# A change to a kernel

A Trainium2 kernel in raw Bass. Each change is traced through the code before it is run; then its result is given, and at the end why.

## The inputs

From the reference program:

~~~python
kernel_name = 'mk_seq_postln_d1_jaxref_r8_4de9b0'
~~~

The reference program's inputs, by name, type and shape:

~~~text
L0_attn_x: float32 [8, 512, 128]
L0_attn_w_qkv: float32 [3072, 128]
L0_attn_w_out: float32 [128, 1024]
L0_attn_b_out: float32 [128]
L0_attn_ln_g: float32 [64]
L0_attn_ln_b: float32 [64]
L0_attn_w1: float32 [16, 64]
L0_attn_b1: float32 [16]
L0_attn_w2: float32 [1, 16]
L0_attn_b2: float32 [1]
L0_ffn_g1: float32 [128]
L0_ffn_Wq: float32 [128, 128]
L0_ffn_Wdkv: float32 [128, 64]
L0_ffn_Wuk: float32 [64, 128]
L0_ffn_Wuv: float32 [64, 128]
L0_ffn_Wo: float32 [128, 128]
L0_ffn_g2: float32 [128]
L0_ffn_gate_w: float32 [128, 8]
L0_ffn_w1: float32 [8, 128, 256]
L0_ffn_w2: float32 [8, 256, 128]
~~~

## The kernel

This version passes the check below. Parts that the changes do not touch are left out, as marked.

~~~python
from contextlib import ExitStack
import numpy as np
import concourse.bass as bass
from concourse import mybir
ALU = mybir.AluOpType
ACT = mybir.ActivationFunctionType
AX = mybir.AxisListType.X
F32 = mybir.dt.float32
F32R = mybir.dt.float32r
BF16 = mybir.dt.bfloat16
NEG_MAX = float(np.finfo(np.float32).min)
ds = bass.ds
B, T, D = 8, 512, 128
P = 128
C = T // P
NC = B * C
H, DH = 16, 64
INNER = H * DH
NI = INNER // P
TOPK = 32
HB = P // TOPK
NH = B // HB
GH = 16
GR0 = 32
LN_EPS = 1e-5
RMS_EPS = 1e-6
MH, MD = 16, 8
LAT = 64
NG = MH // 4
R = 32
SHIFT = 3 * MD
NE, EH = 8, 256
BIG = -1e30
class Chain:
    def __init__(self, eng, sem):
        self.eng, self.sem, self.n, self.base = eng, sem, 0, 0
    def __call__(self, ins):
        self.n += 1
        ins.then_inc(self.sem, 1)
        self.eng.wait_ge(self.sem, self.base + self.n)
def head_at(k):
    return 2 * (k % (H // 2)) + k // (H // 2)
def gated_attention(nc, keep, x, xT, wqkvT, woutT, b_out, ln_g, ln_b, w1gT, b1g, w2gT, b2g):
    X, ident, SR, delta = keep["X"], keep["ident"], keep["SR"], keep["delta"]
    ctx = ExitStack()
    with ctx:
        def sb(name, shape, dt=F32):
            return ctx.enter_context(nc.sbuf_tensor(name, shape, dt))
        def sem(name):
            return ctx.enter_context(nc.semaphore(name))
        XT = sb("XT", [P, B * T])
        WQKV = sb("WQKV", [P, 3 * INNER])
        WOUT = sb("WOUT", [P, NI, D])
        room = sb("room", [P, 8, T])
        Fc, sq, var, hid = (room[:, 2 * i:2 * i + 2, :] for i in range(4))
        wsum = sb("wsum", [P, DH])
        wmean = sb("wmean", [P, 2])
        Wc = sb("Wc", [P, DH])
        w1raw = sb("w1raw", [P, 64])
        w1g = sb("w1g", [P, 64])
# ... lines 61 to 84 left out
        GR = sb("GR", [P, NC, 2 * TOPK + 1])
        Xg = sb("Xg", [P, B * TOPK])
        Xc = sb("Xc", [P, B * TOPK])
        xm = sb("xm", [P, B])
        QK = XT[:, :].rearrange("p (i t) -> p i t", t=B * TOPK)
        V = sb("V", [P, NH, INNER])
        S0 = Fc.rearrange("p n (h t) -> p n h t", t=TOPK)
        mx = sb("mx", [P, NH, 6, H])
        BD = sb("BD", [P, H, P])
        BDT = room[:, 4:8, :].rearrange("p k (q t) -> p (k q) t", t=P)
        OT = sq.rearrange("p k (q t) -> p (k q) t", t=P)
        vmT = sb("vmT", [P, NI, B])
        base = sb("base", [B, D])
        base_all = sb("base_all", [P, B, D])
        bank = [ctx.enter_context(nc.psum_tensor(f"a{i}", [P, 512], F32)) for i in range(8)]
# ... lines 100 to 110 left out
        s_ps, s_sb, s_shift, s_exp, em, bd_ready, bdT_ps, bdT_sb, o_ps, o_sb, dl_ps, dl_sb = (
            sem(n) for n in ("s_ps", "s_sb", "s_shift", "s_exp", "em", "bd_ready", "bdT_ps", "bdT_sb", "o_ps", "o_sb",
                             "dl_ps", "dl_sb"))
        ld_next = sem("ld_next")
        wqk_ps, w1_scaled, w1_high = sem("wqk_ps"), sem("w1_scaled"), sem("w1_high")
        dve_own, pool_own, act_own = sem("dve_own"), sem("pool_own"), sem("act_own")
        block = ctx.enter_context(nc.Block())
        @block.sync
        def _(sp):
            sp.dma_start(WQKV[:, 0:INNER], wqkvT[:, 0:INNER]).then_inc(ld_wq, 16)
            sp.dma_start(gcol[0:DH, :], ln_g).then_inc(ld_gate, 16)
            sp.dma_start(gcol[DH:P, :], ln_g).then_inc(ld_gate, 16)
            sp.dma_start(bcol[0:DH, :], ln_b).then_inc(ld_gate, 16)
            sp.dma_start(bcol[DH:P, :], ln_b).then_inc(ld_gate, 16)
            sp.dma_start(b2col[:, :], b2g).then_inc(ld_gate, 16)
            sp.wait_ge(zeroed, 1)
            for k in range(2):
                sp.dma_start(w1raw[DH * k:DH * k + DH, GR0 * k:GR0 * k + GH], w1gT).then_inc(ld_zero, 16)
                for r in range(2):
                    rows = slice(64 * r + GR0 * k, 64 * r + GR0 * k + GH)
                    sp.dma_start(b1col[rows, :], b1g).then_inc(ld_zero, 16)
                    sp.dma_start(w2col[rows, :], w2gT).then_inc(ld_zero, 16)
            for j in range(4):
                sp.dma_start(XT[:, 2 * T * j:2 * T * (j + 1)], xT[:, 2 * T * j:2 * T * (j + 1)]).then_inc(ld_xT[j], 16)
# ... lines 135 to 139 left out
                sp.dma_start(tile, src).then_inc(ld_next, 16)
            sp.wait_ge(ld_next, 16 * len(keep["loads"]))
        @block.gpsimd
        def _(pool):
            own = Chain(pool, pool_own)
            own(pool.memset(w1raw[:, :], 0.0))
            own(pool.memset(b1col[:, :], 0.0))
            pool.memset(w2col[:, :], 0.0).then_inc(zeroed, 1)
            pool.wait_ge(zeroed, 1)
            own(pool.memset(ident[:, :], 0.0))
            own(pool.memset(ones64[:, :], 0.0))
            own(pool.memset(w2sel[:, :, :], 0.0))
            own(pool.memset(selb[:, :, :], 0.0))
            own(pool.memset(selh[:, :, :], 1.0))
            own(pool.memset(ones8[:, :], 1.0))
            own(pool.memset(ones512[:, :], 1.0))
            own(pool.memset(keep["mhalf"][:, :], -0.5))
            own(pool.memset(keep["tri"][:, :, :], 1.0))
            own(pool.memset(ones64[0:DH, 0:GH], 1.0 / DH))
            own(pool.memset(ones64[DH:P, GR0:GR0 + GH], 1.0 / DH))
            own(pool.affine_select(out=ident[:, :], in_=ident[:, :], compare_op=ALU.not_equal, fill=1.0, base=0,
                               pattern=[[-1, P]], channel_multiplier=1))
            own(pool.affine_select(out=selb[:, :, :], in_=selb[:, :, :], compare_op=ALU.not_equal, fill=1.0, base=0,
                               pattern=[[-1, B], [0, P]], channel_multiplier=1))
            own(pool.affine_select(out=selh[:, :, :], in_=selh[:, :, :], compare_op=ALU.is_ge, fill=0.0, base=0,
                                   pattern=[[1, NH * P]], channel_multiplier=-TOPK))
            own(pool.affine_select(out=selh[:, :, :], in_=selh[:, :, :], compare_op=ALU.is_ge, fill=0.0,
                               base=TOPK - 1, pattern=[[-1, NH * P]], channel_multiplier=TOPK))
            own(pool.iota(iota32[:, :], pattern=[[1, TOPK]], base=0, channel_multiplier=0,
                      allow_small_or_imprecise_dtypes=True))
            for a in range(HB):
                own(pool.iota(rcol[TOPK * a:TOPK * (a + 1), :], pattern=[[0, 1]], base=0, channel_multiplier=1,
                          allow_small_or_imprecise_dtypes=True))
            own(pool.affine_select(out=keep["tri"][:, :, :], in_=keep["tri"][:, :, :], compare_op=ALU.is_gt, fill=0.0,
                               base=0, pattern=[[1, NE], [-1, NE]], channel_multiplier=0))
            pool.memset(BD[:, :, :], 0.0).then_inc(consts, 1)
            pool.wait_ge(consts, 1)
            own(pool.memset(keep["identb"][:, :], 0.0))
            own(pool.memset(keep["maskb"][:, :], 0.0))
            own(pool.affine_select(out=keep["identb"][:, :], in_=keep["identb"][:, :], compare_op=ALU.not_equal,
                               fill=1.0, base=0, pattern=[[-1, P]], channel_multiplier=1))
            for at in (0, T - P):
                tri = keep["maskb"][:, at:at + P]
                own(pool.affine_select(out=tri, in_=tri, compare_op=ALU.is_ge, fill=BIG, base=0, pattern=[[-1, P]],
                                       channel_multiplier=1))
            pool.wait_ge(wc_ready, 2)
            own(pool.memset(keep["qs"][:, :, :, :, :].bitcast(F32), 0.0))
            own(pool.memset(keep["ks"][:, :, :, :, :].bitcast(F32), 0.0))
            own(pool.memset(keep["ks"][:, :, :, :, SHIFT:SHIFT + 2].bitcast(F32), 1.0))
            pool.wait_ge(gr_ready, 1)
            own(pool.memset(keep["va"][:, :, :, :], 0.0))
            own(pool.memset(keep["va"][:, :, :, MD:MD + 1], 1.0))
            pool.wait_ge(w1_high, 1)
            own(pool.tensor_tensor(keep["w1l"][:, :, :], keep["w1raw"], keep["w1h"][:, :, :].bitcast(F32),
                                   ALU.subtract))
            pool.wait_ge(ld_x, 16)
            pool.wait_ge(base_sb, 2)
            for b in range(B):
                ts = slice(C * b, C * b + C)
                own(pool.tensor_tensor(X[:, ts, :], X[:, ts, :],
                                       base_all[:, b, :].unsqueeze(1).broadcast_to([P, C, D]), ALU.add))
        @block.tensor
        def _(pe):
            mm = nc.tensor.matmul
            pe.wait_ge(ld_gate, 16 * 5)
            pe.wait_ge(ld_zero, 16 * 10)
            for r in range(2):
                last = mm(bank[7][64 * r:64 * r + 64, 0:1], w1raw[:, :], bcol[:, :], start=True, stop=True)
            last.then_inc(cb_ps, 1)
            pe.wait_ge(wc_ready, 1)
            pe.wait_ge(consts, 1)
            def features(j):
                pe.wait_ge(ld_xT[j], 16)
                if j >= 2:
                    pe.wait_ge(f_sb, 2 * (j - 1))
                for k in range(2):
                    b = 2 * j + k
                    last = mm(bank[j % 2][DH * k:DH * k + DH, :], Wc[:, :], XT[:, T * b:T * b + T],
                              start=True, stop=True)
                last.then_inc(f_ps, 1)
            features(0)
            for j in range(B // 2):
                if j + 1 < B // 2:
                    features(j + 1)
                pe.wait_ge(f_sb, 2 * j + 2)
                i, rows = j // 2, slice(64 * (j % 2), 64 * (j % 2) + 64)
                mm(bank[2 + i][rows, :], w1g[:, :], Fc[:, j % 2, :], start=True, stop=True)
                if j == 2:
                    pe.wait_ge(wc_ready, 2)
                mm(bank[6 + i][rows, :], ones64[:, :], sq[:, j % 2, :], start=True, stop=True).then_inc(g_ps, 1)
            for i in range(NH):
                pe.wait_ge(gelu, i + 1)
                last = mm(bank[0][0:B, :], w2sel[:, i, :], hid[:, i, :], start=(i == 0), stop=(i == NH - 1))
            last.then_inc(sc_ps, 1)
            pe.wait_ge(ld_next, 16 * len(keep["loads"]))
            mm(bank[5][:, 0:2 * D], keep["wd"][:, :], keep["wu"][:, :, :], start=True, stop=True).then_inc(wqk_ps, 1)
            pe.wait_ge(slot_ready, 1)
            pe.wait_ge(sig, 1)
            for c in range(C):
                nc.tensor.transpose(bank[1][:, B * c:B * c + B], slot[:, P * c:P * c + P], ident[0:B, 0:B])
                last = nc.tensor.transpose(bank[1][:, 64 + B * c:64 + B * c + B], gv[:, P * c:P * c + P],
                                           ident[0:B, 0:B])
            last.then_inc(slotT_ps, 1)
            for n in range(NH):
                last = mm(bank[2 + n][:, :], selh[:, n, :], slot[:, :], start=True, stop=True)
            last.then_inc(sr_ps, 1)
            pe.wait_ge(ld_x, 16)
            pe.wait_ge(gr_ready, 1)
            pe.wait_ge(w1_scaled, 1)
            for b in range(B):
                o = (2 * TOPK + 1) * (b % HB)
                for c in range(C):
                    last = mm(bank[4 + b // HB][:, o:o + 2 * TOPK + 1], X[:, C * b + c, :], GR[:, C * b + c, :],
                              start=(c == 0), stop=(c == C - 1))
            last.then_inc(xs_ps, 1)
            pe.wait_ge(xs_sb, 1)
            pe.wait_ge(ld_w, 48)
            pe.wait_ge(sr_sb, 1)
            for i in range(NI):
                if i >= 4:
                    pe.wait_ge(q_sb, i - 3)
                for k in range(2):
                    n = 2 * i + k
                    last = mm(bank[i % 4][:, 256 * k:256 * k + 256], WQKV[:, P * n:P * n + P], Xg[:, :],
                              start=True, stop=True)
                last.then_inc(qk_ps, 1)
            for n in range(NH):
                for k in range(2):
                    if n == 1:
                        pe.wait_ge(v_sb, k + 1)
                    mm(bank[6 + k][:, :], Xc[:, P * n:P * n + P],
                       WQKV[:, 2 * INNER + 512 * k:2 * INNER + 512 * k + 512], start=True, stop=True).then_inc(v_ps, 1)
            for i in range(NI):
                last = mm(bank[4][:, B * i:B * i + B], WQKV[:, 2 * INNER + P * i:2 * INNER + P * i + P], xm[:, :],
                          start=True, stop=True)
            last.then_inc(vm_ps, 1)
            pe.wait_ge(vm_sb, 1)
            for i in range(NI):
                mm(bank[5][0:B, 0:D], vmT[:, i, :], WOUT[:, i, :], start=(i == 0), stop=False)
            mm(bank[5][0:B, 0:D], ones8[:, :], bout[:, :], start=False, stop=True).then_inc(base_ps, 1)
            pe.wait_ge(base_sb, 1)
            for b in range(B):
                last = mm(bank[4 + b // 4][:, D * (b % 4):D * (b % 4) + D], selb[:, b, :], base[:, :],
                          start=True, stop=True)
            last.then_inc(base_ps, 1)
            pe.wait_ge(q_sb, NI // 2)
            pe.wait_ge(k_sb, NI // 2)
            pe.wait_ge(v_sb, 4)
            pe.wait_ge(base_sb, 2)
            for n in range(NH):
                for q in range(4):
                    for k in range(4):
                        h = head_at(4 * q + k)
                        rows = slice(DH * (h % 2), DH * (h % 2) + DH)
                        last = mm(bank[4 * n + q][:, P * k:P * k + P], QK[rows, h // 2, P * n:P * n + P],
                                  QK[rows, NI + h // 2, P * n:P * n + P], start=True, stop=True)
                last.then_inc(s_ps, 1)
            for n in range(NH):
                pe.wait_ge(bd_ready, n + 1)
                for q in range(4):
                    for k in range(4):
                        last = nc.tensor.transpose(bank[4 * n + q][:, P * k:P * k + P], BD[:, 4 * q + k, :],
                                                   ident[:, :])
                    last.then_inc(bdT_ps, 1)
                pe.wait_ge(bdT_sb, 4 * n + 4)
                for k in range(H):
                    h = head_at(k)
                    i = h // 2
                    rows = slice(DH * (h % 2), DH * (h % 2) + DH)
                    last = mm(bank[4 * n + i // 4][rows, P * (i % 4):P * (i % 4) + P], V[:, n, DH * h:DH * h + DH],
                              BDT[:, k, :], start=True, stop=True)
                last.then_inc(o_ps, 1)
                pe.wait_ge(o_sb, 2 * n + 2)
                for i in range(NI):
                    last = mm(bank[4 * n + 2][:, 0:D], OT[:, i, :], WOUT[:, i, :], start=(i == 0),
                              stop=(i == NI - 1))
                last.then_inc(dl_ps, 1)
        @block.scalar
        def _(act):
            A = nc.scalar.activation
            own = Chain(act, act_own)
            for j in range(B // 2):
                act.wait_ge(f_ps, j + 1)
                if j >= 2:
                    act.wait_ge(g_ps, j - 1)
                A(Fc[:, j % 2, :], bank[j % 2][:, :], ACT.Copy).then_inc(f_sb, 1)
                A(sq[:, j % 2, :], bank[j % 2][:, :], ACT.Square).then_inc(f_sb, 1)
            for i in range(NH):
                act.wait_ge(g_used, i + 1)
                A(var[:, i, :], var[:, i, :], ACT.Sqrt).then_inc(std_ready, 1)
            for i in range(NH):
                act.wait_ge(hpre, i + 1)
                A(hid[:, i, :], hid[:, i, :], ACT.Gelu, bias=cbias[:, :]).then_inc(gelu, 1)
            act.wait_ge(sc_sb, 1)
            A(gv[:, :], scores[:, :], ACT.Sigmoid).then_inc(sig, 1)
            wqkv, wgate, wexp2, w1raw = keep["wqkv"], keep["wgate"], keep["wexp2"], keep["w1raw"]
            g1c, g2c = keep["g1c"], keep["g2c"]
            act.wait_ge(ld_next, 16 * len(keep["loads"]))
            act.wait_ge(wqk_ps, 1)
            A(wqkv[:, D:3 * D], bank[5][:, 0:2 * D], ACT.Identity, scale=g1c[:, :]).then_inc(w1_scaled, 1)
            own(A(wqkv[:, 0:D], wqkv[:, 0:D], ACT.Identity, scale=g1c[:, :]))
            own(A(w1raw, w1raw, ACT.Identity, scale=g2c[:, :]))
            A(keep["w1h"][:, :, :], w1raw, ACT.Copy).then_inc(w1_high, 1)
            A(wqkv[:, 0:D], wqkv[:, 0:D], ACT.Copy, scale=MD ** -0.5)
            A(wgate[:, :], wgate[:, :], ACT.Identity, scale=g2c[:, :])
            A(wexp2[:, :, :, :], wexp2[:, :, :, :], ACT.Copy, scale=0.5)
            act.wait_ge(xs_ps, 1)
            for i in range(NI // 2, NI):
                act.wait_ge(qk_ps, i + 1)
                A(QK[:, 2 * i:2 * i + 2, :], bank[i % 4][:, :].rearrange("p (k t) -> p k t", k=2),
                  ACT.Copy).then_inc(k_sb, 1)
            for n in range(NH):
                for k in range(2):
                    act.wait_ge(v_ps, 2 * n + k + 1)
                    A(V[:, n, 512 * k:512 * k + 512], bank[6 + k][:, :], ACT.Copy).then_inc(v_sb, 1)
            def exponentials(n):
                act.wait_ge(s_shift, 2 * n + 1)
                A(mx[:, n, 1, :], mx[:, n, 0, :], ACT.Exp, scale=-1.0).then_inc(em, 1)
                act.wait_ge(s_shift, 2 * n + 2)
                A(S0[:, n, :, :], S0[:, n, :, :], ACT.Exp).then_inc(s_exp, 1)
            exponentials(0)
            for n in range(NH):
                for q in range(4):
                    act.wait_ge(bdT_ps, 4 * n + q + 1)
                    if n and q == 0:
                        act.wait_ge(o_ps, 1)
                    A(BDT[:, 4 * q:4 * q + 4, :], bank[4 * n + q][:, :].rearrange("p (k t) -> p k t", k=4),
                      ACT.Copy).then_inc(bdT_sb, 1)
                if n == 0:
                    exponentials(1)
                act.wait_ge(o_ps, n + 1)
                if n:
                    act.wait_ge(dl_ps, 1)
                for i in range(2):
                    A(OT[:, 4 * i:4 * i + 4, :], bank[4 * n + i][:, :].rearrange("p (k t) -> p k t", k=4),
                      ACT.Copy).then_inc(o_sb, 1)
        @block.vector
        def _(dve):
            V_ = nc.vector
            own = Chain(dve, dve_own)
            dve.wait_ge(ld_wq, 16)
            own(V_.tensor_reduce(wsum[:, :], WQKV[:, 0:INNER].rearrange("p (h e) -> p e h", h=H), AX, ALU.add))
            own(V_.tensor_reduce(wmean[:, 0:1], wsum[:, :], AX, ALU.add))
            own(V_.tensor_scalar(wmean[:, 1:2], wmean[:, 0:1], -1.0 / DH, None, ALU.mult))
            V_.tensor_scalar(Wc[:, :], wsum[:, :], wmean[:, 1:2], 1.0 / H, ALU.add, ALU.mult)
            dve.wait_ge(ld_gate, 16 * 5)
            dve.wait_ge(ld_zero, 16 * 10)
            dve.wait_ge(consts, 1)
            V_.tensor_scalar(w1g[:, :], w1raw[:, :], gcol[:, :], None, ALU.mult)
            for q in range(4):
                rows = slice(32 * q, 32 * q + 32)
                step = B // 2 + B
                last = V_.tensor_copy(w2sel[rows, :, :].rearrange("p i b -> p (i b)")[:, q:q + step + 1:step],
                                      w2col[rows, :].broadcast_to([32, NH]))
            last.then_inc(wc_ready, 1)
            dve.wait_ge(cb_ps, 1)
            V_.tensor_tensor(cbias[:, :], bank[7][:, 0:1], b1col[:, :], ALU.add).then_inc(wc_ready, 1)
            for i in range(NH):
                dve.wait_ge(g_ps, 2 * i + 2)
                V_.tensor_scalar(var[:, i, :], bank[6 + i][:, :], LN_EPS, None, ALU.add).then_inc(g_used, 1)
            for i in range(NH):
                dve.wait_ge(std_ready, i + 1)
                own(V_.reciprocal(var[:, i, :], var[:, i, :]))
                V_.tensor_tensor(hid[:, i, :], bank[2 + i][:, :], var[:, i, :], ALU.mult).then_inc(hpre, 1)
            dve.wait_ge(sc_ps, 1)
            ins = V_.tensor_scalar(scores[:, :], bank[0][0:B, :], b2col[:, :], None, ALU.add)
            ins.then_inc(sc_sb, 1)
            dve.wait_ge(sc_sb, 1)
            src = scores[:, :]
            for i in range(TOPK // 8):
                own(V_.max(top8[:, :], src))
                own(V_.match_replace(cur[:, i % 2, :], top8[:, :], src, NEG_MAX))
                src = cur[:, i % 2, :]
            own(V_.tensor_tensor(mask[:, :], scores[:, :], src, ALU.is_gt))
            own(V_.tensor_tensor_scan(pos[:, :], ones512[:, :], mask[:, :], 0.0, ALU.mult, ALU.add))
            own(V_.tensor_tensor(pos[:, :], pos[:, :], mask[:, :], ALU.mult))
            V_.tensor_scalar(slot[:, :], pos[:, :], -1.0, None, ALU.add).then_inc(slot_ready, 1)
            dve.wait_ge(slotT_ps, 1)
            V_.tensor_copy(slotT[:, :, :], bank[1][:, 0:B * C].rearrange("p (c b) -> p b c", b=B))
            V_.tensor_copy(gT[:, :, :], bank[1][:, 64:64 + B * C].rearrange("p (c b) -> p b c", b=B)
                           ).then_inc(slotT_sb, 1)
            dve.wait_ge(slotT_sb, 1)
            s3 = slotT[:, :, :].rearrange("p b c -> p (b c)").unsqueeze(2).broadcast_to([P, NC, TOPK])
            g3 = gT[:, :, :].rearrange("p b c -> p (b c)").unsqueeze(2).broadcast_to([P, NC, TOPK])
            i3 = iota32[:, :].unsqueeze(1).broadcast_to([P, NC, TOPK])
            own(V_.tensor_tensor(GR[:, :, TOPK:2 * TOPK], s3, i3, ALU.is_equal))
            own(V_.tensor_tensor(GR[:, :, 0:TOPK], GR[:, :, TOPK:2 * TOPK], g3, ALU.mult))
            V_.tensor_scalar(GR[:, :, TOPK:2 * TOPK], GR[:, :, TOPK:2 * TOPK], -1.0 / T, None, ALU.add)
            V_.memset(GR[:, :, 2 * TOPK:], 1.0 / T).then_inc(gr_ready, 1)
            dve.wait_ge(sr_ps, 1)
            for n in range(NH):
                last = V_.tensor_scalar(SR[:, n, :], bank[2 + n][:, :], rcol[:, :], None, ALU.is_equal)
            last.then_inc(sr_sb, 1)
            dve.wait_ge(xs_ps, 1)
            for n in range(NH):
                v = bank[4 + n][:, 0:HB * (2 * TOPK + 1)].rearrange("p (b k) -> p b k", b=HB)
                o = slice(P * n, P * n + P)
                V_.tensor_copy(Xg[:, o].rearrange("p (b k) -> p b k", b=HB), v[:, :, 0:TOPK])
                V_.tensor_copy(Xc[:, o].rearrange("p (b k) -> p b k", b=HB), v[:, :, TOPK:2 * TOPK])
                last = V_.tensor_copy(xm[:, HB * n:HB * n + HB], v[:, :, 2 * TOPK])
            last.then_inc(xs_sb, 1)
            for i in range(NI // 2):
                dve.wait_ge(qk_ps, i + 1)
                V_.tensor_scalar(QK[:, 2 * i:2 * i + 2, :], bank[i % 4][:, :].rearrange("p (k t) -> p k t", k=2),
                                 DH ** -0.5, None, ALU.mult).then_inc(q_sb, 1)
            dve.wait_ge(vm_ps, 1)
            V_.tensor_copy(vmT[:, :, :], bank[4][:, 0:NI * B].rearrange("p (i b) -> p i b", b=B)).then_inc(vm_sb, 1)
            dve.wait_ge(base_ps, 1)
            V_.tensor_copy(base[:, :], bank[5][0:B, 0:D]).then_inc(base_sb, 1)
            dve.wait_ge(base_ps, 2)
            for n in range(2):
                last = V_.tensor_copy(base_all[:, 4 * n:4 * n + 4, :],
                                      bank[4 + n][:, :].rearrange("p (b d) -> p b d", b=4))
            last.then_inc(base_sb, 1)
            for n in range(NH):
                m, e_, s, r, u, _ = (mx[:, n, k, :] for k in range(6))
                dve.wait_ge(s_ps, n + 1)
                for q in range(4):
                    for a in range(HB):
                        rows = slice(TOPK * a, TOPK * a + TOPK)
                        last = V_.tensor_copy(S0[rows, n, 4 * q:4 * q + 4, :],
                                              bank[4 * n + q][rows, :].rearrange("p (k t) -> p k t", k=4)[:, :, rows])
                own(last)
                own(V_.tensor_reduce(m, S0[:, n, :, :], AX, ALU.max))
                V_.tensor_scalar(m, m, 0.0, None, ALU.max).then_inc(s_shift, 1)
                dve.wait_ge(s_shift, 2 * n + 1)
                V_.tensor_tensor(S0[:, n, :, :], S0[:, n, :, :], m.unsqueeze(2).broadcast_to([P, H, TOPK]),
                                 ALU.subtract).then_inc(s_shift, 1)
                dve.wait_ge(em, n + 1)
                dve.wait_ge(s_exp, n + 1)
                own(V_.tensor_reduce(s, S0[:, n, :, :], AX, ALU.add))
                own(V_.scalar_tensor_tensor(out=s, in0=e_, scalar=float(T - TOPK), in1=s, op0=ALU.mult, op1=ALU.add))
                own(V_.reciprocal(r, s))
                V_.tensor_tensor(u, e_, r, ALU.mult)
                own(V_.tensor_tensor(S0[:, n, :, :], S0[:, n, :, :], r.unsqueeze(2).broadcast_to([P, H, TOPK]),
                                     ALU.mult))
                if n:
                    dve.wait_ge(bdT_ps, 4)
                for a in range(HB):
                    rows = slice(TOPK * a, TOPK * a + TOPK)
                    last = V_.tensor_tensor(BD[rows, :, rows], S0[rows, n, :, :],
                                            u[rows].unsqueeze(2).broadcast_to([TOPK, H, TOPK]), ALU.subtract)
                last.then_inc(bd_ready, 1)
            for n in range(NH):
                dve.wait_ge(dl_ps, n + 1)
                V_.tensor_copy(delta[:, n, :], bank[4 * n + 2][:, 0:D]).then_inc(dl_sb, 1)
SCORES = [(cs, p) for cs in ((0, 1), (2,), (3,)) for p in (0, 1)]
WEIGHTS = [(kcs, p) for kcs in ((0,), (1,), (2, 3)) for p in (1, 0)]
SCORE_STEPS, WEIGHT_STEPS = len(SCORES), len(WEIGHTS)
SLOTS = NG * WEIGHT_STEPS
AHEAD = 9
HALF = T // 2
SELECT_AT = (2, 4, 6, 6)
VALUE_AT = (3, 5, 6, 7)
ADD_LAG = 2
UNIT_FROM = 12
IN_TURN = ("apply", "turn", "attnT", "project", "tokensT", "logits", "again", "keys", "queries", "nextT", "qkv", "hidden",
           "down")
BANKS = 3
AT = {
    2: [(-1, "turn", 0)],
    3: [(-1, "turn", 1), (0, "values", 3), (0, "shift", 1)],
    4: [(-1, "turn", 2), (0, "again", 1)],
    5: [(-1, "turn", 3)],
    6: [(-1, "attnT", 0)],
    7: [(-1, "project", 0), (-1, "statistics", 0), (0, "keys", 3)],
    8: [(-1, "moments", 0), (-1, "root", 0), (0, "queries", 3)],
    9: [(1, "values", 0), (-1, "scale", 0), (-1, "residuals", 0), (0, "shift", 2)],
    10: [(-1, "tokensT", 0), (-1, "split", 0), (0, "again", 2)],
    11: [(-1, "logits", 0), (-1, "rank", 0)],
    12: [(-1, "compare", 0), (1, "keys", 0)],
    13: [(-1, "count", 0), (-1, "combine", 0), (1, "queries", 0), (2, "next", 0)],
    14: [(-2, "norm", 0), (-2, "norm root", 0)],
    15: [(1, "values", 1), (2, "nextT", 0), (-2, "result", 0), (0, "shift", 3)],
    16: [(0, "again", 3)],
    18: [(2, "qkv", 0), (2, "parts", 0)],
    19: [(1, "keys", 1), (2, "qkv", 1), (2, "parts", 1)],
    20: [(1, "queries", 1), (2, "qkv", 2), (2, "parts", 2)],
    21: [(1, "values", 2), (2, "qkv", 3), (2, "parts", 3), (1, "shift", 0)],
    22: [(1, "again", 0)],
}
AT[1] = [(0, "keys", 2)]
AT[2].append((0, "queries", 2))
START = {}
LATER = {2: (0, 1), 3: (0, 12), 4: (1, 1), 5: (2, 1), 6: (3, 1), 7: (4, 1)}
def layer_norm(b, apply, deviations, variances, offset):
    for at, steps in ((apply, ["apply"]), (deviations, ["deviations"]), (variances, ["variances", "first root"]),
                      (offset, ["offset", "normalize", "scale root"])):
        START.setdefault(at, []).extend((what, b, 0) for what in steps)
layer_norm(0, (-2, 8), (-2, 8), (-2, 8), (-2, 10))
layer_norm(1, (-2, 9), (-2, 9), (-2, 9), (-1, 11))
for b in range(2, B):
    trip, slot = LATER[b]
    layer_norm(b, *((trip, slot + i) for i in range(4)))
def expert_units():
    units = []
    for e in range(NE):
        upto = 2 * NE if e == NE - 2 else min(2 * NE, 2 * e + 3)
        units += [("hidden", k) for k in range(sum(u[0] == "hidden" for u in units), upto)] + [("down", e)]
    slots = range(UNIT_FROM, UNIT_FROM + SLOTS)
    placed = []
    for slot, (what, n) in zip(slots, units):
        placed.append((slot, what, n))
        if what == "hidden":
            placed.append((slot + 1, "gate", n))
        else:
            placed.append((slot + 1, "sum", n))
            placed.append((slot + ADD_LAG, "add", n))
    return placed
def order_of_trip(b):
    units = expert_units()
    steps = []
    def put(what, of, n):
        if 0 <= of < B:
            steps.append((what, of, n))
    def experts(slot, kinds):
        for at, what, n in units:
            if what in kinds and at % SLOTS == slot:
                put(what, b - 1 - at // SLOTS, n)
    def value(slot):
        for kc, at in enumerate(VALUE_AT):
            g, i = divmod(slot - at, WEIGHT_STEPS)
            if i == 0:
                of, n = divmod(NG * C * b + C * g + kc, NG * C)
                put("value", of, n)
                if kc == C - 1:
                    put("heads", of, n // C)
    def select(slot):
        for kc, at in enumerate(SELECT_AT):
            g, i = divmod(slot - at, WEIGHT_STEPS)
            if i == 0:
                of, n = divmod(NG * C * b + C * g + kc, NG * C)
                put("select", of, n)
    for slot in range(SLOTS):
        n = slot + AHEAD
        select(slot)
        together = len(SCORES[n % SCORE_STEPS][0]) == 2
        if together:
            put("mask", b + n // SLOTS, n % SLOTS)
        put("weight", b, slot)
        put("score", b + n // SLOTS, n % SLOTS)
        if not together:
            put("mask", b + n // SLOTS, n % SLOTS)
        experts(slot, ("gate", "sum", "add"))
        put("maximum", b + n // SLOTS, n % SLOTS)
        value(slot)
        for after, what, k in AT.get(slot, []):
            put(what, b + after, k)
        steps += START.get((b, slot), [])
        experts(slot, ("hidden", "down"))
    return steps
def causal_attention_and_experts(nc, keep, out):
    X, ident, identb, maskb = keep["X"], keep["ident"], keep["identb"], keep["maskb"]
    qs, ks, mhalf, tri, SR, delta = (keep[n] for n in ("qs", "ks", "mhalf", "tri", "SR", "delta"))
    wqkv, wo, va, hid = (keep[n] for n in ("wqkv", "wo", "va", "hid"))
    w1h, w1l, wexp2, wgate = (keep[n] for n in ("w1h", "w1l", "wexp2", "wgate"))
    ctx = ExitStack()
    with ctx:
        def sb(name, shape, dt=F32):
            return ctx.enter_context(nc.sbuf_tensor(name, shape, dt))
        def sem(name):
            return ctx.enter_context(nc.semaphore(name))
        st1, mv1 = sb("st1", [P, C, 6]), sb("mv1", [P, 2, C, 2])
        ve1, rs1, off1 = sb("ve1", [P, 2, C]), sb("rs1", [P, 2, C]), sb("off1", [P, 2, C])
        sq1, me1, r1 = sb("sq1", [P, 2, C]), sb("me1", [P, 2, C]), sb("r1", [P, 2, C])
        xr = sb("xr", [P, C, D])
        xrT = sb("xrT", [P, T])
        qT = sb("qT", [P, 2, T], F32R)
        qT2 = sb("qT2", [P, 2, T], F32R)
        kT = sb("kT", [P, NG, T], F32R)
        negmax = sb("negmax", [P, 2, C, 4])
        prob = sb("prob", [P, C, 4, T])
        oT = sb("oT", [P, NG, T])
        rden = sb("rden", [P, C, MH])
# ... lines 614 to 624 left out
        before, equal = sb("before", [P, C, NE, NE]), sb("equal", [P, C, NE, NE])
# ... lines 626 to 633 left out
        psS = ctx.enter_context(nc.psum_tensor("psS", [P, 2, 512], F32))
        psW = ctx.enter_context(nc.psum_tensor("psW", [P, 2, 512], F32))
        psV = ctx.enter_context(nc.psum_tensor("psV", [P, 512], F32))
        turns = [ctx.enter_context(nc.psum_tensor(f"turn{k}", [P, 512], F32)) for k in range(BANKS)]
# ... lines 638 to 647 left out
        def bank(*step):
            return turns[bank_of[step][0]]
        def is_full(*step):
            return full[bank_of[step][0]]
        def is_free(*step):
            return free[bank_of[step][0]]
        def wait_full(eng, *step):
            eng.wait_ge(is_full(*step), bank_of[step][1] + 1)
        def wait_free(eng, *step):
            eng.wait_ge(is_free(*step), bank_of[step][1] + 1)
        def wait(eng, name, count):
            if count > 0:
                eng.wait_ge(s[name], count)
# ... lines 661 to 663 left out
        def _(sp):
            for b in range(B):
                sp.wait_ge(s["out_ready"], b + 1)
                sp.dma_start(out_v[:, C * b:C * b + C, :], outb[:, :, :]).then_inc(s["out_done"], 16)
            sp.wait_ge(s["out_done"], 16 * B)
# ... lines 669 to 727 left out
        def _(pe):
            mm, tr = nc.tensor.matmul, nc.tensor.transpose
            for step in order:
                what, b, n = step
# ... lines 732 to 735 left out
                if what == "apply":
                    i, a = divmod(b, HB)
                    rows = slice(TOPK * a, TOPK * a + TOPK)
                    for c in range(C):
                        last = mm(into[:, D * c:D * c + D], SR[rows, i, P * c:P * c + P], delta[rows, i, :],
                                  start=True, stop=True, tile_position=(TOPK * a, 0))
                    last.then_inc(is_full(*step), 1)
                elif what == "nextT":
# ... lines 744 to 747 left out
                elif what == "qkv":
                    if n == 0:
                        wait_free(pe, "nextT", b, 0)
                    mm(into[:, 0:3 * D], xrT[:, P * n:P * n + P], wqkv[:, :], start=True,
                       stop=True).then_inc(is_full(*step), 1)
                elif what in ("keys", "queries", "again"):
                    stack = ks if what == "keys" else qs
# ... lines 755 to 776 left out
                elif what == "project":
                    wait_free(pe, "attnT", b, 0)
                    for c in range(C):
                        last = mm(into[:, D * c:D * c + D], attnT[:, P * c:P * c + P], wo[:, :], start=True,
                                  stop=True)
                    last.then_inc(is_full(*step), 1)
                elif what == "tokensT":
# ... lines 784 to 787 left out
                elif what == "logits":
                    wait_free(pe, "tokensT", b, 0)
                    for c in range(C):
                        last = mm(into[:, NE * c:NE * c + NE], tT[:, P * c:P * c + P], wgate[:, :], start=True,
                                  stop=True)
                    last.then_inc(is_full(*step), 1)
                elif what == "hidden":
# ... lines 795 to 797 left out
                    for i, (w, v) in enumerate(((w1h, tTh), (w1h, tTl), (w1l, tTh))):
                        last = mm(into[:, :], w[:, e, P * k:P * k + P], v[:, :], start=(i == 0), stop=(i == 2))
                    last.then_inc(is_full(*step), 1)
                elif what == "down":
                    for k in range(2):
                        wait_free(pe, "hidden", b, 2 * n + k)
                    for c in range(C):
                        for k in range(2):
                            last = mm(into[:, D * c:D * c + D], hid[:, n % 2, k, P * c:P * c + P],
                                      wexp2[:, n, k, :], start=(k == 0), stop=(k == 1))
                    last.then_inc(is_full(*step), 1)
                elif what == "score":
# ... lines 810 to 817 left out
                    for i, c in enumerate(cs):
                        keys = max(P * (c + 1), HALF)
                        for j in range(2):
                            row = R * (2 * p + j)
                            last = mm(psS[:, j, HALF * i:HALF * i + keys],
                                      qT[row:row + SHIFT, u % 2, P * c:P * c + P],
                                      kT[row:row + SHIFT, g, 0:keys], start=(len(cs) == 1), stop=(c == 1),
                                      tile_position=(row, 0))
                    if len(cs) == 2:
                        last.then_inc(s["s_ps"], 1)
                elif what == "mask":
                    g, i = divmod(n, SCORE_STEPS)
                    cs, p = SCORES[i]
                    if len(cs) == 2:
                        wait(pe, "max_ready", SCORE_STEPS * (NG * b + g) + i)
                        for j in range(2):
                            mm(psS[:, j, :], identb[:, :], maskb[:, :], start=True, stop=False)
                    else:
                        at = P * cs[0]
                        for j in range(2):
                            last = mm(psS[:, j, at:at + P], identb[:, :], maskb[:, 0:P], start=False, stop=True)
                        last.then_inc(s["s_ps"], 1)
                elif what == "weight":
# ... lines 841 to 846 left out
                    for i, kc in enumerate(kcs):
                        q0 = min(P * kc, HALF)
                        for j in range(2):
                            row = R * (2 * p + j)
                            last = mm(psW[:, j, HALF * i:HALF * i + T - q0],
                                      kT[row:row + SHIFT + 2, g, P * kc:P * kc + P],
                                      qT2[row:row + SHIFT + 2, u % 2, q0:T], start=True, stop=True,
                                      tile_position=(row, 0))
                    last.then_inc(s["st_ps"], 1)
                elif what == "value":
# ... lines 857 to 861 left out
                    for a in range(4):
                        last = mm(psV[R * a:R * a + R, P * kc:T], va[:, kc, 4 * g + a, :],
                                  prob[:, kc, a, P * kc:T], start=(kc == 0), stop=(kc == C - 1),
                                  tile_position=(0, R * a))
                    last.then_inc(s["pv_done"], 1)
        @block.scalar
        def _(act):
            A = nc.scalar.activation
# ... lines 870 to 948 left out
        def _(dve):
            V = nc.vector
            own = Chain(dve, s["own_dve"])
            for what, b, n in order:
# ... lines 953 to 986 left out
                elif what == "maximum":
# ... lines 988 to 991 left out
                    for i, c in enumerate(cs):
                        last = V.tensor_reduce(negmax[:, u % 2, c, 2 * p:2 * p + 2],
                                               psS[:, :, HALF * i:HALF * i + P * (c + 1)], AX, ALU.max, negate=True)
                    last.then_inc(s["max_ready"], 1)
                elif what == "shift":
# ... lines 997 to 1046 left out
                elif what == "gate":
                    e, k = divmod(n, 2)
                    dve.wait_ge(s["tanh_ready"], 2 * NE * b + n + 1)
                    if k == 0 and (b or e >= 2):
                        wait_full(dve, "down", b if e >= 2 else b - 1, (e - 2) % NE)
                    V.scalar_tensor_tensor(out=hid[:, e % 2, k, :], in0=tanh[:, n % 2, :], scalar=1.0,
                                           in1=bank("hidden", b, n)[:, :], op0=ALU.add,
                                           op1=ALU.mult).then_inc(is_free("hidden", b, n), 1)
# ... lines 1055 to 1075 left out
INPUTS = ["x", "xT", "wqkvT", "woutT", "b_out", "ln_g", "ln_b", "w1gT", "b1g", "w2gT", "b2g"]
def program(nc, ins, out):
    with ExitStack() as ctx:
        def sb(name, shape, dt=F32):
            return ctx.enter_context(nc.sbuf_tensor(name, shape, dt))
        keep = {
# ... lines 1082 to 1095 left out
            "g2c": sb("g2c", [P, 1]),
            "hid": sb("hid2", [P, 2, 2, T]),
            "mhalf": sb("mhalf", [P, NC]),
        }
        keep.update(wqkv=sb("wqkv", [P, 3 * D]), wo=sb("wo", [P, D]), wd=sb("wd", [LAT, D]),
                    wu=sb("wu", [LAT, 2, D]), g1c=sb("g1c", [P, 1]))
        keep["w1raw"] = keep["hid"][:, :, :, :].rearrange("p a k t -> p (a k t)").rearrange("p (e h) -> p e h", e=NE)
        keep["loads"] = [(keep["wd"][:, :], ins["WdkvT"]), (keep["wu"][:, 0, :], ins["Wuk"]),
                         (keep["wu"][:, 1, :], ins["Wuv"]), (keep["g1c"][:, :], ins["g1"]),
# ... lines 1105 to 1110 left out
def kernel(**inputs):
# ... lines 1112 to 1115 left out
    laid = {
# ... lines 1117 to 1120 left out
        "b_out": a["attn_b_out"].reshape(1, D),
        "ln_g": a["attn_ln_g"].reshape(DH, 1),
        "ln_b": a["attn_ln_b"].reshape(DH, 1),
        "w1gT": a["attn_w1"].T,
        "b1g": a["attn_b1"].reshape(GH, 1),
# ... lines 1126 to 1140 left out
    for name, v in laid.items():
        arrays[f"in_{name}"] = v = np.ascontiguousarray(v)
        ins[name] = nc.dram_tensor(f"in_{name}", v.shape, mybir.dt.from_np(v.dtype), kind="ExternalInput").ap()
    out = nc.dram_tensor("out", tokens.shape, F32, kind="ExternalOutput").ap()
# ... lines 1145 to 1148 left out
~~~

## The check

Each version is built for the chip and then run in the instruction-level simulator with its race detector on. The run must end, and the outputs must be finite and agree with the reference within bounds. A version can fail by a data race, a semaphore race, a deadlock, NaN or inf, wrong values, a read of memory that it has not written, or a refusal by the build. The simulator fills memory that was never written with NaN and refuses most reads of bytes that still belong to an earlier tile.

## Change 1, to the kernel above

~~~diff
--- before.py
+++ after.py
@@ -287,12 +287,14 @@
             pe.wait_ge(v_sb, 4)
             pe.wait_ge(base_sb, 2)
             for n in range(NH):
-                for q in range(4):
-                    for k in range(4):
-                        h = head_at(4 * q + k)
-                        rows = slice(DH * (h % 2), DH * (h % 2) + DH)
-                        last = mm(bank[4 * n + q][:, P * k:P * k + P], QK[rows, h // 2, P * n:P * n + P],
-                                  QK[rows, NI + h // 2, P * n:P * n + P], start=True, stop=True)
+                for odd in range(2):
+                    rows = slice(DH * odd, DH * odd + DH)
+                    for i in range(NI):
+                        for a in range(HB):
+                            at = P * n + TOPK * a
+                            last = mm(bank[4 * n + odd][TOPK * a:TOPK * a + TOPK, TOPK * i:TOPK * i + TOPK],
+                                      QK[rows, i, at:at + TOPK], QK[rows, NI + i, at:at + TOPK], start=True, stop=True,
+                                      tile_position=(DH * odd, TOPK * a))
                 last.then_inc(s_ps, 1)
             for n in range(NH):
                 pe.wait_ge(bd_ready, n + 1)
@@ -454,12 +456,11 @@
             for n in range(NH):
                 m, e_, s, r, u, _ = (mx[:, n, k, :] for k in range(6))
                 dve.wait_ge(s_ps, n + 1)
-                for q in range(4):
-                    for a in range(HB):
-                        rows = slice(TOPK * a, TOPK * a + TOPK)
-                        last = V_.tensor_copy(S0[rows, n, 4 * q:4 * q + 4, :],
-                                              bank[4 * n + q][rows, :].rearrange("p (k t) -> p k t", k=4)[:, :, rows])
+                for odd in range(2):
+                    last = V_.tensor_copy(S0[:, n, NI * odd:NI * odd + NI, :],
+                                          bank[4 * n + odd][:, 0:NI * TOPK].rearrange("p (k t) -> p k t", t=TOPK))
                 own(last)
+                own(V_.transpose(Xg[:, :], Xc[:, :]))
                 own(V_.tensor_reduce(m, S0[:, n, :, :], AX, ALU.max))
                 V_.tensor_scalar(m, m, 0.0, None, ALU.max).then_inc(s_shift, 1)
                 dve.wait_ge(s_shift, 2 * n + 1)
~~~

### Trace

1. The hunks in order.
   - Hunk 1, tensor block: the score matmuls for `bank[4 * n + q]`, q 0..3 (K=64, M=128, N=128), become 32x32 products into `bank[4 * n + odd]`, odd 0..1, with `tile_position=(DH * odd, TOPK * a)`. `last.then_inc(s_ps, 1)` stays once per n.
   - Hunk 2, vector block: sixteen-block diagonal copies per n become two whole-partition copies into `S0`.
   - Hunk 2 also adds `own(V_.transpose(Xg[:, :], Xc[:, :]))`, touching `Xg`, `Xc` and `dve_own`.

2. Head order. `head_at(k)` is `2 * (k % 8) + k // 8`. With k = 8*odd + i it gives h = 2i + odd. The removed code used `rows` at 64*(h % 2) = 64*odd, and tile h // 2 = i. The new operands are `QK[rows, i, ...]` and `QK[rows, NI + i, ...]`.
   - k=0: odd 0, i 0, head 0.
   - k=9: odd 1, i 1, head 3; `head_at(9)` = 2*1+1 = 3.
   - k=15: odd 1, i 7, head 15.
   
   The copy puts bank column block i in `S0[:, n, 8 * odd + i, :]`, which is slot k. The order agrees with the later `head_at(k)` for V.

3. Block placement. For n=1, a=3, i=7: at = 128 + 96 = 224, operands are columns 224..255 of 256, and the output is partitions 96..127, columns 224..255. Out is lhsT.T @ rhs, so partition 96+q is query 224+q and the column is key 224+t. The removed copy took, for rows 96..127, the key columns `rows` of that head: the same 32x32 block. Are all elements of `S0` covered? Per odd, 4 values of a fill 128 partitions and 8 values of i fill 256 columns; the copy reads `[:, 0:NI * TOPK]` = 256 columns as [P, 8, 32]. Nothing unwritten is read, and the scale is already in the query half through `DH ** -0.5`.

4. Matmul operands. K is 64 rows starting at 0 or 64, M is 32, N is 32. The row position 64*odd matches where both QK operands start, and column position 32a matches the output's start partition. The Trainium skill's page on TensorE states just that match, at 0/32/64/96. Output is fp32, 128 bytes wide, within one bank. A 64-row by 32-column tile combines a row group and a column group, which the masks allow independently. The printed "value" step already places fp32 work at column 96 through `tile_position=(0, R * a)`, and the old score slices used 64 rows at 64. No illegality shows.

5. Do tiles collide inside PSUM? The Trainium skill's page on PSUM says different row tiles may not reach one bank at once, while column tiles of disjoint partitions may. Row tile 0 (odd=0) goes to banks 0 and 4; row tile 64 (odd=1) goes to banks 1 and 5. No bank receives both. The four a values in one bank write four separate quadrants. Each matmul has start=True, clearing bits in its bank and quadrant, but no group accumulates, so columns already written for smaller i keep their data.

6. Who held these banks before?
   - Banks 0 and 1 held the QK projections, i%4 in {0,1}, read by DVE for i 0..3 and ACT for i 4..7: `pe.wait_ge(q_sb, NI // 2)` and `pe.wait_ge(k_sb, NI // 2)` cover them.
   - Banks 4 and 5 held the base rows, read into `base_all`: `pe.wait_ge(base_sb, 2)` covers them.
   
   These waits stand before the loop, unchanged.

7. Banks 2, 3, 6, 7 no longer carry scores; their next writer is the BD transpose. Earlier readers there are the QK copies (2, 3) and the V copies (6, 7), covered by the same q_sb, k_sb and `pe.wait_ge(v_sb, 4)`. Banks 0 and 1 (n=0) are rewritten by the transposes only after `bd_ready` 1. DVE posts that after the two score copies, the chain and the BD writes. Likewise banks 4 and 5 after `bd_ready` 2.

8. Does the signal suffice? For n=0, s_ps reaches 1 on the last matmul (odd 1, i 7, a 3); n=1 takes it to 2. Matmuls start and complete in program order by the skill's TensorE account, so all 64 of an n have landed when DVE passes `dve.wait_ge(s_ps, n + 1)`. While DVE reads banks 0 and 1, PE may write banks 4 and 5: different banks.

9. `own(last)` waits on the second copy; the first precedes it on the strict FIFO queue, so the reduce sees both. The intervening transpose also ends in its own wait. Chain counts just grow by one per n; `self.n` follows the calls, so no constant goes stale.

10. The transpose. Is `Xc` written? Both `V_.tensor_copy(Xc[:, o]...)` fill 128 columns, all partitions, signalled by xs_sb; DVE later waits on qk_ps, posted by PE after `pe.wait_ge(xs_sb, 1)`, so the writes are complete. Is `Xg` still being read? Its readers are the QK matmuls, before V, vm, base and scores on PE; `s_ps` >= 1 follows them. PE reads of `Xc` may overlap a read harmlessly, and are finished too.

11. Does anyone use the transposed `Xg` afterwards? The printed attention code reads `Xg` only in the QK loop, now past. QK lives in `XT`, a separate tensor, and `Xg` is not in `keep`. The result is dead. The second trip rewrites the same bytes, ordered by `own`.

12. Is the instruction legal? Both operands are SBUF fp32 [128, 256] starting at partition 0, distinct, with both dimensions multiples of 32, as the skill's 32x32 block path asks. Whether fp32 is accepted is not stated by the Trainium skill; this remains a small build risk. The values are finite.

13. Weighing: no fault follows from the printed lines. The riskiest new access is the mixed row and column tile write into shared banks, closed by `bank[4 * n + odd]` giving each row tile its own bank. The dead transpose costs time but changes no output. The forecast is that the version passes, with the remaining doubt on builder acceptance of the tile shape and the fp32 transpose.

Verdict before the run: it passes the check (chance of passing: 84 in 100).

### Result

The version passed the check.

## Why change 1 passed

A near version failed with a data race:

~~~text
RaceCondition: Single-core race (core 0)
WRITE(room) without proper synchronization with prior op WRITE(room) which is DVE instruction #69, but this WRITE is only synchronized with DVE instructions through #66.
Prior Instruction I-764 : DVE StreamTranspose wait:S[dve_own]>=26 out=[dt.float32@room_set+2048:[[4096, 128], [1, 512]]] in=[dt.float32@room_set+3072:[[4096, 128], [1, 512]]]  update:S[dve_own]++1
Current Instruction I-614 : ACT Activation wait:S[bdT_ps]>=1 out=[dt.float32@room_set+2048:[[4096, 128], [1, 512]]] in=[dt.float32@a0_set:[[512, 128], [1, 512]], 0, 1, 0] func=ActivationFunctionType.Copy  update:S[bdT_sb]++1
~~~

From that version to this one:

~~~diff
--- before.py
+++ after.py
@@ -461,5 +461,5 @@
                                           bank[4 * n + odd][:, 0:NI * TOPK].rearrange("p (k t) -> p k t", t=TOPK))
                 own(last)
-                own(V_.transpose(var.rearrange("p n t -> p (n t)")[:,0:512], hid.rearrange("p n t -> p (n t)")[:, 0:512]))
+                own(V_.transpose(Xg[:, :], Xc[:, :]))
                 own(V_.tensor_reduce(m, S0[:, n, :, :], AX, ALU.max))
                 V_.tensor_scalar(m, m, 0.0, None, ALU.max).then_inc(s_shift, 1)
~~~

The place most easily broken is the added transpose, because it runs once per n and its second trip overlaps the scalar engine's work for n=0.

In the near version it wrote `var`, which is `room[:, 4:6, :]`. `BDT` is `room[:, 4:8, :]`, so both start 2048 elements into `room`, the offset the message prints for both writes.

The printed `dve_own>=26` places I-764 at n=1. Own calls before the score loop number 18, n=0 adds seven, and `own(last)` of n=1 is the 26th. I-614 waits on `bdT_ps>=1`, which the tensor engine posts after `pe.wait_ge(bd_ready, n + 1)` with n=0. That orders it after the n=0 `BD` writes only. The prior op is DVE #69 and the order reaches #66, so the gap fits the two n=1 score copies and the transpose.

This version's `own(V_.transpose(Xg[:, :], Xc[:, :]))` uses two tensors with their own `sb` allocations outside `room`. Their last other users are the QK and V matmuls (and, for writes, the earlier vector copies), all before the first `s_ps` increment, so `dve.wait_ge(s_ps, n + 1)` covers them.

The deciding rule is the message's: two writes to the same bytes by different engines, here DVE and ACT, need a semaphore path between them. The aliasing comes from the code.

The trace in hindsight. The forecast was right. Steps 10 and 11 decided it: they put every reader of `Xg` and `Xc` before `s_ps`, noted that the transposed result is not read, and covered the second trip with `own`. Step 13 ranked the mixed row and column tiles as riskiest, whereas the near run failed at the transpose operands; the tile layout was common to both versions. The result settles the doubts left in steps 12 and 13: the build accepted the fp32 transpose and the 64-row by 32-column tile positions. Whether a chip treats those tiles as step 5 argues was not run.

To carry over. When an added instruction in a per-n loop writes a scratch buffer, check which views share that storage and whether another engine, released by trip n, is using them during trip n+1.
